# A change to a kernel

A Trainium2 kernel in Tile for eight cores. Each change is traced through the code before it is run; then its result is given, and at the end why.

## The reference

~~~python
import numpy as np
import jax
import jax.numpy as jnp
def _softmax(x, axis=-1):
    return jax.nn.softmax(x, axis=axis)
def _gelu(x):
    return jax.nn.gelu(x, approximate=True)
def _silu(x):
    return jax.nn.silu(x)
def _sigmoid(x):
    return jax.nn.sigmoid(x)
def _layernorm(x, axis=-1, eps=1e-05):
    m = jnp.mean(x, axis=axis, keepdims=True)
    v = jnp.var(x, axis=axis, keepdims=True)
    return (x - m) / jnp.sqrt(v + eps)
def _scatter_add(tgt, idx, src, axis=0):
    return tgt.at[idx].add(src)
def _segment_sum(src, seg, n):
    return jax.ops.segment_sum(src, seg, n)
kernel_name = 'mk_adaln_d1_jaxref_r4_543b01'
def setup_float32(seed: int=0):
    np.random.seed(seed)
    _w = jnp.asarray
    def _L0_attn_setup():
        import jax, jax.numpy as jnp
        import numpy as np
        B, L, D, DIN, S, R, K = (2, 256, 256, 512, 16, 64, 4)
        key = jax.random.key(0)
        ks = jax.random.split(key, 8)
        f = lambda k, sh, sc: jax.random.normal(k, sh, jnp.float32) * sc
        return {'x': f(ks[0], (B, L, D), 1.0), 'norm_w': jnp.ones((D,), jnp.float32), 'W_in': f(ks[1], (D, 2 * DIN), D ** (-0.5)), 'conv_w': f(ks[2], (DIN, 1, K), 0.5), 'conv_b': jnp.zeros((DIN,), jnp.float32), 'W_x': f(ks[3], (DIN, R + 2 * S), DIN ** (-0.5)), 'W_dt': f(ks[4], (R, DIN), R ** (-0.5)), 'b_dt': f(ks[5], (DIN,), 0.1), 'A_log': jnp.log(jnp.broadcast_to(jnp.arange(1, S + 1, dtype=jnp.float32), (DIN, S))), 'D_skip': jnp.ones((DIN,), jnp.float32), 'W_out': f(ks[6], (DIN, D), DIN ** (-0.5))}
    _L0_attn_in = _L0_attn_setup()
    def _L0_ffn_setup():
        import jax, jax.numpy as jnp
        import numpy as np
        E, K, D, F = (8, 2, 256, 1024)
        EPS = 1e-06
        B, S = (2, 256)
        key = jax.random.key(0)
        ks = jax.random.split(key, 6)
        s_in = 1.0 / np.sqrt(D)
        s_mid = 1.0 / np.sqrt(F)
        return {'x': jax.random.normal(ks[0], (B, S, D), dtype=jnp.float32), 'Wg': jax.random.normal(ks[1], (D, E), dtype=jnp.float32) * s_in, 'gamma': jnp.ones((E, D), dtype=jnp.float32), 'beta': jnp.zeros((E, D), dtype=jnp.float32), 'W1': jax.random.normal(ks[2], (E, D, F), dtype=jnp.float32) * s_in, 'b1': jnp.zeros((E, F), dtype=jnp.float32), 'W2': jax.random.normal(ks[3], (E, F, D), dtype=jnp.float32) * s_mid, 'b2': jnp.zeros((E, D), dtype=jnp.float32)}
    _L0_ffn_in = _L0_ffn_setup()
    _L0_c = _w((lambda *s: np.random.randn(*s).astype(np.float32) * 0.05)(8, 256))
    _L0_wmod = _w((lambda *s: np.random.randn(*s).astype(np.float32) * 0.05)(256, 6 * 256) * 256 ** (-0.5))
    _d = {'L0_attn_x': _L0_attn_in['x'], 'L0_attn_norm_w': _L0_attn_in['norm_w'], 'L0_attn_W_in': _L0_attn_in['W_in'], 'L0_attn_conv_w': _L0_attn_in['conv_w'], 'L0_attn_conv_b': _L0_attn_in['conv_b'], 'L0_attn_W_x': _L0_attn_in['W_x'], 'L0_attn_W_dt': _L0_attn_in['W_dt'], 'L0_attn_b_dt': _L0_attn_in['b_dt'], 'L0_attn_A_log': _L0_attn_in['A_log'], 'L0_attn_D_skip': _L0_attn_in['D_skip'], 'L0_attn_W_out': _L0_attn_in['W_out'], 'L0_ffn_Wg': _L0_ffn_in['Wg'], 'L0_ffn_gamma': _L0_ffn_in['gamma'], 'L0_ffn_beta': _L0_ffn_in['beta'], 'L0_ffn_W1': _L0_ffn_in['W1'], 'L0_ffn_b1': _L0_ffn_in['b1'], 'L0_ffn_W2': _L0_ffn_in['W2'], 'L0_ffn_b2': _L0_ffn_in['b2'], 'L0_c': _L0_c, 'L0_wmod': _L0_wmod}
    _x0 = _d['L0_attn_x']
    _d['L0_attn_x'] = jax.random.normal(jax.random.fold_in(jax.random.key(0), 1), (8, 512, 256), dtype=_x0.dtype)
    del _x0
    return _d
def reference_float32(L0_attn_x, L0_attn_norm_w, L0_attn_W_in, L0_attn_conv_w, L0_attn_conv_b, L0_attn_W_x, L0_attn_W_dt, L0_attn_b_dt, L0_attn_A_log, L0_attn_D_skip, L0_attn_W_out, L0_ffn_Wg, L0_ffn_gamma, L0_ffn_beta, L0_ffn_W1, L0_ffn_b1, L0_ffn_W2, L0_ffn_b2, L0_c, L0_wmod):
    def _L0_attn_ref(x, norm_w, W_in, conv_w, conv_b, W_x, W_dt, b_dt, A_log, D_skip, W_out):
        import jax, jax.numpy as jnp
        import numpy as np
        B, L, D, DIN, S, R, K = (2, 256, 256, 512, 16, 64, 4)
        eps = 1e-05
        xn = x * jax.lax.rsqrt(jnp.mean(x * x, axis=-1, keepdims=True) + eps) * norm_w
        xz = xn @ W_in
        xi, z = jnp.split(xz, 2, axis=-1)
        xt = jnp.transpose(xi, (0, 2, 1))
        xc = jax.lax.conv_general_dilated(xt, conv_w, (1,), [(K - 1, 0)], feature_group_count=DIN)
        xc = jnp.transpose(xc, (0, 2, 1)) + conv_b
        xc = jax.nn.silu(xc)
        xd = xc @ W_x
        dt, Bm, Cm = jnp.split(xd, [R, R + S], axis=-1)
        dt = jax.nn.softplus(dt @ W_dt + b_dt)
        A = -jnp.exp(A_log)
        dA = jnp.exp(dt[..., None] * A)
        dBu = (dt * xc)[..., None] * Bm[:, :, None, :]
        def comb(c1, c2):
            a1, b1 = c1
            a2, b2 = c2
            return (a1 * a2, a2 * b1 + b2)
        _, h = jax.lax.associative_scan(comb, (dA, dBu), axis=1)
        y = jnp.einsum('blds,bls->bld', h, Cm) + D_skip * xc
        y = y * jax.nn.silu(z)
        return x + y @ W_out
    def _L0_ffn_ref(x, Wg, gamma, beta, W1, b1, W2, b2):
        import jax, jax.numpy as jnp
        import numpy as np
        E, K, D, F = (8, 2, 256, 1024)
        EPS = 1e-06
        B, S = (2, 256)
        orig_shape = x.shape
        xf = x.reshape(-1, orig_shape[-1])
        scores = xf @ Wg
        w, idx = jax.lax.top_k(scores, K)
        w = jax.nn.softmax(w, axis=-1)
        mu = jnp.mean(xf, axis=-1, keepdims=True)
        var = jnp.var(xf, axis=-1, keepdims=True)
        xhat = (xf - mu) * jax.lax.rsqrt(var + EPS)
        normed = xhat[None, :, :] * gamma[:, None, :] + beta[:, None, :]
        h = jax.nn.relu(jnp.einsum('end,edf->enf', normed, W1) + b1[:, None, :])
        out = jnp.einsum('enf,efd->end', h, W2) + b2[:, None, :] + xf[None, :, :]
        cw = jnp.sum(w[..., None] * jax.nn.one_hot(idx, E, dtype=w.dtype), axis=1)
        y = jnp.einsum('ne,end->nd', cw, out)
        return y.reshape(orig_shape)
    x = L0_attn_x
    mod = (_silu(L0_c) @ L0_wmod).reshape(L0_c.shape[0], 6, 1, -1)
    sa, ca, ga, sb, cb, gb = (mod[:, 0], mod[:, 1], mod[:, 2], mod[:, 3], mod[:, 4], mod[:, 5])
    ga = (2 * (ga >= 0) - 1) * jnp.maximum(jnp.abs(ga), 0.25)
    gb = (2 * (gb >= 0) - 1) * jnp.maximum(jnp.abs(gb), 0.25)
    h = _layernorm(x, axis=-1) * (1 + ca) + sa
    x = x + ga * _L0_attn_ref(h, L0_attn_norm_w, L0_attn_W_in, L0_attn_conv_w, L0_attn_conv_b, L0_attn_W_x, L0_attn_W_dt, L0_attn_b_dt, L0_attn_A_log, L0_attn_D_skip, L0_attn_W_out)
    h = _layernorm(x, axis=-1) * (1 + cb) + sb
    x = x + gb * _L0_ffn_ref(h, L0_ffn_Wg, L0_ffn_gamma, L0_ffn_beta, L0_ffn_W1, L0_ffn_b1, L0_ffn_W2, L0_ffn_b2)
    return x
_drawn_inputs = setup_float32
def setup_float32(seed=0):
    import zlib
    import numpy as np
    out = dict(_drawn_inputs(seed))
    spreads = {'L0_attn_norm_w': (1.0, 0.2),
     'L0_attn_conv_b': (0.0, 0.274),
     'L0_attn_D_skip': (1.0, 0.6),
     'L0_ffn_gamma': (1.0, 0.6),
     'L0_ffn_beta': (0.0, 0.664),
     'L0_ffn_b1': (0.0, 0.644),
     'L0_ffn_b2': (0.0, 0.464)}
    factors = {'L0_attn_b_dt': 4.999}
    for name, (base, spread) in spreads.items():
        noise = np.random.default_rng([zlib.crc32(name.encode()), seed]).standard_normal(out[name].shape)
        drawn = base * np.exp(spread * noise) if base else spread * noise
        out[name] = jnp.asarray(drawn.astype(out[name].dtype))
    for name, factor in factors.items():
        out[name] = (out[name] * factor).astype(out[name].dtype)
    return out
def setup_inputs():
    return {k: jnp.asarray(v).astype(jnp.bfloat16) for k, v in setup_float32(0).items()}
def reference(**inputs):
    out = reference_float32(**{k: v.astype(jnp.float32) for k, v in inputs.items()})
    return jax.tree.map(lambda v: v.astype(jnp.bfloat16), out)
~~~

## The kernel

This version passes the check below.

~~~python
from contextlib import ExitStack
import concourse.bass as bass
import concourse.tile as tile
from concourse import mybir
F32 = mybir.dt.float32
BF = mybir.dt.bfloat16
F16 = mybir.dt.float16
ALU = mybir.AluOpType
AF = mybir.ActivationFunctionType
PSUM = bass.MemoryType.PSUM
L, D, DIN, S, R, KC = 512, 256, 512, 16, 64, 4
NE, F = 8, 1024
NF = F // 128
NT = L // 128
ND = DIN // 128
NC = 8
RX = R + 2 * S
CORES = ("core_a", "core_b", "hbm")
def input_shard_spec():
    return {
        "L0_attn_x": (CORES, None, None),
        "L0_c": (CORES, None),
        "L0_ffn_W1": (CORES, None, None),
        "L0_ffn_gamma": (CORES, None),
        "L0_ffn_beta": (CORES, None),
        "L0_ffn_b1": (CORES, None),
    }
def kernel(tc, ins, outs):
    with ExitStack() as es:
        _body(tc, ins, outs[0], es)
def _body(tc, ins, out, es):
    nc = tc.nc
    V, A, G, PE, SP = nc.vector, nc.scalar, nc.gpsimd, nc.tensor, nc.sync
    es.enter_context(nc.allow_non_contiguous_dma(reason="small vectors"))
    W = es.enter_context(tc.tile_pool(name="w", bufs=1))
    K = es.enter_context(tc.tile_pool(name="k", bufs=2))
    K1 = es.enter_context(tc.tile_pool(name="k1", bufs=1))
    K3 = es.enter_context(tc.tile_pool(name="k3", bufs=3))
    DR = es.enter_context(tc.tile_pool(name="dr", bufs=2, space=bass.MemoryType.DRAM))
    PD = es.enter_context(tc.tile_pool(name="pd", bufs=2, space=PSUM))
    PB = es.enter_context(tc.tile_pool(name="pb", bufs=1, space=PSUM))
    PZ = es.enter_context(tc.tile_pool(name="pz", bufs=2, space=PSUM))
    PS = es.enter_context(tc.tile_pool(name="ps", bufs=2, space=PSUM))
    def pd(shape=(128, 4, 128), dt=F32):
        return PD.tile(list(shape), dt, name="pd", tag="pd")
    def ps(shape=(128, 4, 128), dt=F32):
        return PS.tile(list(shape), dt, name="ps", tag="ps")
    def pz(shape=(128, 4, 128), dt=F32):
        return PZ.tile(list(shape), dt, name="pz", tag="pz")
    w1g = W.tile([128, NE, 2 * F], BF, name="w1g")
    every = [W.tile([128, NC, D], BF, name="every%d" % t) for t in range(NT)]
    def after(ins, *prev):
        for q in prev:
            tc.add_manual_dep(ins.ins, q.ins.name, mybir.DependencyInfo(mybir.DependencyClass.NoSync, mybir.DependencyReason.DATA),
                              reason="table order")
        return ins
    state = {"set": None, "users": []}
    def use_set(name):
        p = after(A.preload_act_table_set(name), *state["users"])
        state["set"], state["users"] = p, []
    def in_set(ins):
        state["users"].append(after(ins, state["set"]))
    cc = es.enter_context(tc.collective(replica_groups=[list(range(NC))], shared_outs=[w1g[:]] + [e[:] for e in every], sems=1 + NT))
    use_set("silu_and_others")
    def load(shape, src, name, eng=SP, dt=BF, pool=W, tag=None):
        t = pool.tile(shape, dt, name=name, tag=tag or name)
        eng.dma_start(t[:], src)
        return t
    x_sb = W.tile([128, NT, D], BF, name="x_sb")
    xsrc = ins["L0_attn_x"][0].rearrange("(t p) d -> p t d", p=128)
    c_sb = load([128, 2], ins["L0_c"][0].rearrange("(k p) -> p k", p=128), "c_sb")
    wmod = W.tile([128, 2, 1536], BF, name="wmod")
    wms = ins["L0_wmod"].rearrange("(k p) m -> p k m", p=128)
    SP.dma_start(wmod[:, :, 0:512], wms[:, :, 0:512])
    SP.dma_start(x_sb[:, 0, :], xsrc[:, 0, :])
    w_in = load([128, 2, 2 * DIN], ins["L0_attn_W_in"].rearrange("(k p) m -> p k m", p=128), "w_in")
    nw = load([128, 2], ins["L0_attn_norm_w"].rearrange("(k p) -> p k", p=128), "nw", A)
    cw_in = load([128, ND, KC], ins["L0_attn_conv_w"].rearrange("(k p) o t -> p k (o t)", p=128), "cw_in", A)
    cbr = load([ND, 128], ins["L0_attn_conv_b"].rearrange("(k p) -> k p", p=128), "cbr")
    w_x = load([128, ND, RX], ins["L0_attn_W_x"].rearrange("(k p) m -> p k m", p=128), "w_x")
    w_dt = load([R, DIN], ins["L0_attn_W_dt"][:, :], "w_dt")
    bdr = load([ND, 128], ins["L0_attn_b_dt"].rearrange("(k p) -> k p", p=128), "bdr")
    al = load([128, ND, S], ins["L0_attn_A_log"].rearrange("(k p) s -> p k s", p=128), "al")
    SP.dma_start(x_sb[:, 1:, :], xsrc[:, 1:, :])
    w1 = load([128, 2, F], ins["L0_ffn_W1"][0].rearrange("(k p) f -> p k f", p=128), "w1")
    gam = load([128, 2], ins["L0_ffn_gamma"][0].rearrange("(k p) -> p k", p=128), "gam")
    bet = load([128, 2], ins["L0_ffn_beta"][0].rearrange("(k p) -> p k", p=128), "bet")
    b1 = load([1, F], ins["L0_ffn_b1"][:, :], "b1")
    dsk = load([128, ND], ins["L0_attn_D_skip"].rearrange("(k p) -> p k", p=128), "dsk")
    SP.dma_start(wmod[:, :, 512:], wms[:, :, 512:])
    w_out = load([128, ND, D], ins["L0_attn_W_out"].rearrange("(k p) m -> p k m", p=128), "w_out")
    wg = load([128, 2, NE], ins["L0_ffn_Wg"].rearrange("(k p) e -> p k e", p=128), "wg")
    b2 = load([NE, D], ins["L0_ffn_b2"][:, :], "b2")
    w2 = []
    def load_w2(tag):
        e = len(w2)
        w2.append(load([128, NF, D], ins["L0_ffn_W2"][e].rearrange("(k p) d -> p k d", p=128), "w2_%d" % e, tag=tag))
    for e in range(4):
        load_w2("w2_%d" % e)
    ones = W.tile([128, 128], F32, name="ones")
    V.memset(ones[:], 1.0)
    mhalf = W.tile([128, 3], F32, name="mhalf")
    V.memset(mhalf[:], -0.5)
    eps5 = W.tile([128, 1], F32, name="eps5")
    V.memset(eps5[:], 1e-5)
    eps6 = W.tile([128, 1], F32, name="eps6")
    V.memset(eps6[:], 1e-6)
    ind = W.tile([ND, ND, 128], BF, name="ind")
    G.affine_select(out=ind[:], in_=ones[0:ND, :].unsqueeze(1).to_broadcast([ND, ND, 128]), compare_op=ALU.is_equal, fill=0.0, base=0,
                    pattern=[[-1, ND], [0, 128]], channel_multiplier=1)
    inv = W.tile([1, 128], BF, name="inv")
    V.memset(inv[:], 1.0 / D)
    ident_f = W.tile([128, 128], F32, name="ident_f")
    G.affine_select(out=ident_f[:], in_=ones[:], compare_op=ALU.is_equal, fill=0.0, base=0, pattern=[[-1, 128]], channel_multiplier=1)
    ident = W.tile([128, 128], BF, name="ident")
    V.tensor_copy(ident[:], ident_f[:])
    xi = W.tile([128, ND, L + KC - 1], BF, name="xi")
    G.memset(xi[:, :, 0:KC - 1], 0.0)
    def diag(dst, col, n):
        G.affine_select(out=dst, in_=col.unsqueeze(2).to_broadcast([128, n, 128]), compare_op=ALU.is_equal, fill=0.0, base=0,
                        pattern=[[0, n], [-1, 128]], channel_multiplier=1)
    th_c = W.tile([128, 2], F32, name="th_c")
    in_set(A.activation(th_c[:], c_sb[:], AF.Tanh, scale=0.5))
    sc = W.tile([128, 2], F32, name="sc")
    V.scalar_tensor_tensor(sc[:], th_c[:], 1.0, c_sb[:], ALU.add, ALU.mult)
    scf = K1.tile([128, 2, 128], F32, name="scf", tag="ot")
    scr = W.tile([128, 4, 128], BF, name="scr")
    for k in range(2):
        V.tensor_scalar(scf[:, k, :], ones[:], sc[:, k:k + 1], 0.5, ALU.mult, ALU.mult)
    V.tensor_copy(scr[:, 0:2, :], scf[:])
    V.tensor_sub(scr[:, 2:4, :], scf[:], scr[:, 0:2, :])
    mod = W.tile([128, 4, D], F32, name="mod")
    def modrows(j):
        p = PB.tile([128, 512], F32, name="pacc" if j == 2 else "py")
        for k in range(4):
            PE.matmul(p[:], scr[:, k, :], wmod[:, k % 2, j * 512:(j + 1) * 512], start=(k == 0), stop=(k == 3))
        return p
    p = modrows(0)
    sa = W.tile([128, D], F32, name="sa")
    ca1 = W.tile([128, D], F32, name="ca1")
    V.tensor_scalar_add(ca1[:], p[:, D:], 1.0)
    A.copy(sa[:], p[:, 0:D])
    win = W.tile([128, 2, 2 * DIN], BF, name="win")
    nw32 = W.tile([128, 2], F32, name="nw32")
    V.tensor_copy(nw32[:], nw[:])
    for k in range(2):
        A.activation(win[:, k, :], w_in[:, k, :], AF.Copy, scale=nw32[:, k:k + 1])
    cdiag = W.tile([128, ND * KC, 128], BF, name="cdiag")
    diag(cdiag[:], cw_in[:].rearrange("p a b -> p (a b)"), ND * KC)
    Aneg = W.tile([128, ND, S], F32, name="Aneg")
    xnT = W.tile([128, 2, L], BF, name="xnT")
    hga = W.tile([128, NT, D], F32, name="hga")
    szg = W.tile([128, NT, ND, 128], BF, name="szg")
    xc = W.tile([128, NT, ND, 128], BF, name="xc")
    xd = W.tile([RX, L], BF, name="xd")
    dts, uTs = {}, {}
    tsl = lambda t: slice(t * 128, (t + 1) * 128)
    def pre_ln(t0, t1):
        n = t1 - t0
        mv = K.tile([128, 3, 2], F32, name="mv1")
        for t in range(t0, t1):
            st = K.tile([128, 6], F32, name="st1")
            V.bn_stats(st[:], x_sb[:, t, :])
            V.bn_aggr(mv[:, t - t0, :], st[:])
        rs = K.tile([128, 3], F32, name="rs1")
        V.tensor_scalar_add(rs[:, 0:n], mv[:, 0:n, 1], 1e-5)
        G.tensor_tensor(rs[:, 0:n], rs[:, 0:n], mhalf[:, 0:n], ALU.pow)
        yield
        ss = K.tile([128, 3], F32, name="ss1")
        for t in range(t0, t1):
            j = t - t0
            xh = K1.tile([128, D], F32, name="xh1")
            V.tensor_scalar(xh[:], x_sb[:, t, :], mv[:, j, 0:1], rs[:, j:j + 1], ALU.subtract, ALU.mult)
            V.tensor_mul(xh[:], xh[:], ca1[:])
            V.tensor_add(hga[:, t, :], xh[:], sa[:])
            sq = K1.tile([128, D], BF, name="sq1")
            A.activation(sq[:], hga[:, t, :], AF.Square, accum_out=ss[:, j:j + 1])
            yield
        V.tensor_scalar(ss[:, 0:n], ss[:, 0:n], 1.0 / D, 1e-5, ALU.mult, ALU.add)
        G.tensor_tensor(ss[:, 0:n], ss[:, 0:n], mhalf[:, 0:n], ALU.pow)
        for t in range(t0, t1):
            xn = K1.tile([128, D], BF, name="xn1")
            V.tensor_scalar_mul(xn[:], hga[:, t, :], ss[:, t - t0:t - t0 + 1])
            p = (pz if t else ps)([128, 2, 128], BF)
            for k in range(2):
                PE.transpose(p[:, k, :], xn[:, k * 128:(k + 1) * 128], ident[:])
            V.tensor_copy(xnT[:, :, tsl(t)], p[:])
            yield
    def proj_x(t, pool):
        p = pool()
        for k in range(ND):
            for j in range(2):
                PE.matmul(p[:, k, :], win[:, j, tsl(k)], xnT[:, j, tsl(t)], start=(j == 0), stop=(j == 1))
        return p
    def put_x(t, p):
        A.copy(xi[:, :, KC - 1 + t * 128:KC - 1 + (t + 1) * 128], p[:])
    def proj_z(t, pool):
        p = pool()
        for k in range(ND):
            for j in range(2):
                PE.matmul(p[:, k, :], win[:, j, DIN + k * 128:DIN + (k + 1) * 128], xnT[:, j, tsl(t)], start=(j == 0), stop=(j == 1))
        return p
    def conv(t, pool):
        p = pool()
        PE.matmul(p[:], cbr[:], ind[:], start=True, stop=False)
        for k in range(ND):
            for j in range(KC):
                PE.matmul(p[:, k, :], cdiag[:, k * KC + j, :], xi[:, k, t * 128 + j:t * 128 + j + 128], start=False, stop=(k == ND - 1 and j == KC - 1))
        return p
    def silu(dst, p):
        in_set(A.activation(dst, p[:], AF.Silu))
    def pre_dt(t):
        p = ps([RX, 128])
        for k in range(ND):
            PE.matmul(p[:], w_x[:, k, :], xc[:, t, k, :], start=(k == 0), stop=(k == ND - 1))
        yield
        V.tensor_copy(xd[:, tsl(t)], p[:])
        p = ps()
        PE.matmul(p[:], bdr[:], ind[:], start=True, stop=False)
        yield
        for k in range(ND):
            PE.matmul(p[:, k, :], w_dt[:, tsl(k)], xd[0:R, tsl(t)], start=False, stop=(k == ND - 1))
        p2 = ps([128, S])
        PE.matmul(p2[:], xd[:, tsl(t)], ident[0:RX, R:R + S], start=True, stop=True)
        crep = creps[t] = K.tile([128, S, 128], BF, name="crep")
        cd = DR.tile([S, 128], BF, name="cd")
        SP.dma_start(cd[:], xd[R + S:R + 2 * S, tsl(t)])
        SP.dma_start(crep[:], cd[:].unsqueeze(0).to_broadcast([128, S, 128]))
        yield
        bt = K1.tile([128, S], BF, name="bt")
        V.tensor_copy(bt[:], p2[:])
        xm = K1.tile([128, ND, 128], F32, name="xm")
        V.tensor_scalar_min(xm[:], p[:], 40.0)
        yield
        A.activation(xm[:], xm[:], AF.Exp)
        in_set(A.activation(xm[:], xm[:], AF.Ln, bias=ones[:, 0:1]))
        bd = bds[t] = K.tile([128, S, 128], BF, name="bd")
        diag(bd[:], bt[:], S)
        yield
        dt = dts[t] = K.tile([128, ND, 128], F32, name="dt")
        V.tensor_max(dt[:], p[:], xm[:])
        u = K1.tile([128, ND, 128], BF, name="u")
        V.tensor_mul(u[:], dt[:], xc[:, t])
        yield
        p = ps([128, ND, 128], BF)
        for k in range(ND):
            PE.transpose(p[:, k, :], u[:, k, :], ident[:])
        yield
        uTs[t] = K.tile([128, DIN], BF, name="uT")
        V.tensor_copy(uTs[t][:], p[:].rearrange("p k d -> p (k d)"))
        yield
    bds, creps = {}, {}
    hls, dAs, crs, pys, pds, hss, hcs = {}, {}, {}, {}, {}, {}, {}
    def exps(g):
        i, q = divmod(g, 4)
        t, k = divmod(i, ND)
        if q == 0:
            dAs[i] = K3.tile([128, S, 128], F16, name="dA")
        dA = dAs[i]
        for s in range(q * 4, q * 4 + 4):
            A.activation(dA[:, s, :], dts[t][:, k, :], AF.Exp, scale=Aneg[:, k, s:s + 1])
    def first(g):
        i, q = divmod(g, 4)
        t, k = divmod(i, ND)
        dA = dAs[i]
        if t == 0:
            V.memset(dA[:, q * 4:q * 4 + 4, 0:1], 0.0)
        elif q == 3:
            crs[i] = K.tile([128, S], BF, name="cr")
            V.tensor_mul(crs[i][:], dA[:, :, 0], hls[t - 1, k][:])
            V.memset(dA[:, :, 0:1], 0.0)
    def dbu(g):
        i, q = divmod(g, 4)
        t, k = divmod(i, ND)
        qs = slice(q * 4, q * 4 + 4)
        p = pds[g] = pd()
        PE.matmul(p[:], uTs[t][:, tsl(k)], bds[t][:, qs, :], start=True, stop=(t == 0))
        if t > 0:
            PE.matmul(p[:, :, 0], ident[:], crs[i][:, qs], start=False, stop=True)
    def scan(g):
        i, q = divmod(g, 4)
        t, k = divmod(i, ND)
        if q % 2 == 0:
            hss[g // 2] = K3.tile([128, 8, 128], BF, name="hs")
        hs = hss[g // 2]
        a = (q % 2) * 4
        V.tensor_tensor_scan(hs[:, a:a + 4, :].rearrange("p a b -> p (a b)"), dAs[i][:, q * 4:q * 4 + 4, :].rearrange("p a b -> p (a b)"),
                             pds[g][:].rearrange("p a b -> p (a b)"), 0.0, ALU.mult, ALU.add)
    def hmulc(m):
        i, q = divmod(m, 2)
        t, k = divmod(i, ND)
        hs = hss[m]
        if t < NT - 1:
            if q == 0:
                hls[t, k] = K.tile([128, S], BF, name="hl%d" % k)
            G.tensor_copy(hls[t, k][:, q * 8:q * 8 + 8], hs[:, :, 127])
        hc = hcs[m] = K3.tile([128, 8, 128], BF, name="hc")
        (V if m >= NG // 2 - 2 else G).tensor_mul(hc[:], hs[:], creps[t][:, q * 8:q * 8 + 8, :])
    def ysum(m):
        i, q = divmod(m, 2)
        t, k = divmod(i, ND)
        if k == 0 and q == 0:
            pys[t] = PB.tile([128, ND, 128], F32, name="py")
        py = pys[t]
        if q == 0:
            PE.matmul(py[:, k, :], ddiag[:, k, :], xc[:, t, k, :], start=True, stop=False)
        for s in range(8):
            PE.matmul(py[:, k, :], ident[:], hcs[m][:, s, :], start=False, stop=(q == 1 and s == 7))
    x1s, h2s, xes, cwTs, r2s = {}, {}, {}, {}, {}
    def rstd(var, eps, name):
        r = K.tile([128, 1], F32, name=name)
        in_set(A.activation(r[:], var, AF.Ln, bias=eps[:]))
        A.activation(r[:], r[:], AF.Exp, scale=-0.5)
        return r
    def post(t):
        yg = K1.tile([128, ND, 128], BF, name="yg")
        V.tensor_mul(yg[:], pys[t][:], szg[:, t])
        yield
        po = ps([128, D])
        for k in range(ND):
            PE.matmul(po[:], yg[:, k, :], w_out[:, k, :], start=(k == 0), stop=(k == ND - 1))
        yield
        x1 = K.tile([128, D], F32, name="x1")
        V.tensor_add(x1[:], po[:], hga[:, t, :])
        st = K1.tile([128, 6], F32, name="st2")
        mv = K.tile([128, 2], F32, name="mv2")
        V.bn_stats(st[:], x1[:])
        V.bn_aggr(mv[:], st[:])
        yield
        rs = rstd(mv[:, 1:2], eps5, "rs2")
        yield
        h2 = K1.tile([128, D], F32, name="h2")
        V.tensor_scalar(h2[:], x1[:], mv[:, 0:1], rs[:], ALU.subtract, ALU.mult)
        E2 = V
        E2.tensor_mul(h2[:], h2[:], cb1)
        E2.tensor_add(h2[:], h2[:], sb)
        yield
        p = ps([128, 2, 128])
        for k in range(2):
            PE.transpose(p[:, k, :], h2[:, tsl(k)], ident_f[:])
        st = K.tile([128, 6], F32, name="st3")
        mv = K.tile([128, 2], F32, name="mv3")
        V.bn_stats(st[:], h2[:])
        V.bn_aggr(mv[:], st[:])
        yield
        h2T = K1.tile([128, 2, 128], F32, name="h2T")
        V.tensor_copy(h2T[:], p[:])
        rs3 = rstd(mv[:, 1:2], eps6, "rs3")
        yield
        p = ps([128, NE])
        for k in range(2):
            PE.matmul(p[:], h2T[:, k, :], wg32[:, k, :], start=(k == 0), stop=(k == 1))
        xh3 = K1.tile([128, D], F32, name="xh3")
        V.tensor_scalar(xh3[:], h2[:], mv[:, 0:1], rs3[:], ALU.subtract, ALU.mult)
        xp = K1.tile([128, D], BF, name="xp")
        V.tensor_scalar_add(xp[:], xh3[:], 1.0)
        yield
        scs = K1.tile([128, NE], F32, name="scs")
        V.tensor_copy(scs[:], p[:])
        m8 = K.tile([128, 8], F32, name="m8")
        V.max(m8[:], scs[:])
        nm = K.tile([128, 1], F32, name="nm")
        V.tensor_scalar_mul(nm[:], m8[:, 0:1], -1.0)
        yield
        ex = K.tile([128, NE], F32, name="ex")
        A.activation(ex[:], scs[:], AF.Exp, bias=nm[:])
        yield
        sm = K.tile([128, 1], F32, name="sm")
        V.scalar_tensor_tensor(ex[:], scs[:], m8[:, 1:2], ex[:], ALU.is_ge, ALU.mult, accum_out=sm[:])
        V.reciprocal(sm[:], sm[:])
        cw = K.tile([128, NE], BF, name="cw")
        V.tensor_scalar_mul(cw[:], ex[:], sm[:])
        yield
        dg = K1.tile([128, NE, 128], BF, name="dg")
        diag(dg[:], cw[:], NE)
        p = ps([NE, 128])
        PE.matmul(p[:], cw[:], ident[:], start=True, stop=True)
        yield
        cwT = K.tile([NE, 128], BF, name="cwT")
        V.tensor_copy(cwT[:], p[:])
        xe = K.tile([128, 2, NE, 128], BF, name="xe")
        xes[t], cwTs[t], r2s[t] = xe, cwT, x1
        for q in range(2):
            pp = [ps(), ps()]
            for k in range(2):
                PE.matmul(pp[k][:], xp[:, tsl(k)], dg[:, q * 4:q * 4 + 4, :], start=True, stop=True)
            yield
            V.tensor_copy(xe[:, 0, q * 4:q * 4 + 4, :], pp[0][:])
            A.copy(xe[:, 1, q * 4:q * 4 + 4, :], pp[1][:])
            if q == 0:
                if t == 0:
                    cc.wait_inc(cc.sems[0], 16, acquire=[w1g[:]])
                moe_q.append(moe(t))
            yield
        G.tensor_mul(h2[:], h2[:], gb)
        G.tensor_add(x1[:], h2[:], x1[:])
        yield
    paccs, moe_q = {}, []
    def moe(t):
        pacc, xe = PB.tile([128, D], F32, name="pacc"), xes[t]
        def second(m, hb):
            e, q = divmod(m, 2)
            for j in range(4):
                ft = q * 4 + j
                PE.matmul(pacc[:], hb[:, j, :], w2[e][:, ft, :], start=False, stop=(e == NE - 1 and ft == NF - 1))
        def relu(m):
            hb = hbs[m] = K3.tile([128, 4, 128], BF, name="hb")
            A.activation(hb[:], pm.pop(m)[:], AF.Relu)
        pm, hbs, n = {}, {}, 2 * NE
        for m in range(n + 2):
            if m < n:
                e, q = divmod(m, 2)
                p = pm[m] = pz()
                for j in range(4):
                    ft = q * 4 + j
                    for k in range(2):
                        PE.matmul(p[:, j, :], w1g[:, e, k * F + ft * 128:k * F + (ft + 1) * 128], xe[:, k, e, :], start=(k == 0), stop=(k == 1))
            if 0 < m <= n:
                relu(m - 1)
            if m == 2:
                PE.matmul(pacc[:], cwTs[t][:], b2[:], start=True, stop=False)
            if m > 1:
                second(m - 2, hbs[m - 2])
            yield
        paccs[t] = pacc
        fin(t)
        yield
    def fin(t):
        ot = K1.tile([128, D], F32, name="ot")
        FE = V if t == NT - 1 else G
        V.tensor_mul(ot[:], paccs[t][:], gb)
        ob = K.tile([128, D], BF, name="ob")
        FE.tensor_add(ob[:], ot[:], r2s[t][:])
        cc.remote_dma_broadcast_einops(every[t][:], ob[:], remote_sem=cc.sems[1 + t], repeat="R p f -> S p R f")
    def put(t):
        cc.wait_inc(cc.sems[1 + t], 16, acquire=[every[t][:]])
        SP.dma_start(out[:, tsl(t), :].rearrange("r p d -> p r d"), every[t][:])
    sb, cb1, ga, gb = mod[:, 1, :], mod[:, 2, :], mod[:, 0, :], mod[:, 3, :]
    wg32 = W.tile([128, 2, NE], F32, name="wg32")
    def fold_m():
        gam32 = W.tile([128, 2], F32, name="gam32")
        V.tensor_copy(gam32[:], gam[:])
        bmg = W.tile([128, 2], F32, name="bmg")
        V.tensor_sub(bmg[:], bet[:], gam32[:])
        V.tensor_scalar_mul(bmg[:], bmg[:], 1.0 / D)
        mfold = W.tile([128, 2, 2, 128], BF, name="mfold")
        for kp in range(2):
            for k in range(2):
                if k == kp:
                    V.tensor_scalar(mfold[:, kp, k, :], ident_f[:], gam32[:, k:k + 1], bmg[:, k:k + 1], ALU.mult, ALU.add)
                else:
                    V.tensor_scalar_mul(mfold[:, kp, k, :], ones[:], bmg[:, kp:kp + 1])
        yield
        folds.append(mfold)
    folds = []
    def fold_w1():
        mfold = folds[0]
        w1m = K1.tile([128, 2, F], BF, name="w1m", tag="win_raw")
        for k in range(2):
            for hf in range(2):
                p = pz([128, 512])
                sl = slice(hf * 512, hf * 512 + 512)
                for kp in range(2):
                    PE.matmul(p[:], mfold[:, kp, k, :], w1[:, kp, sl], start=(kp == 0), stop=False)
                PE.matmul(p[:], inv[:], b1[:, sl], start=False, stop=True)
                yield
                if hf:
                    A.copy(w1m[:, k, sl], p[:])
                else:
                    V.tensor_copy(w1m[:, k, sl], p[:])
                yield
        cc.remote_dma_broadcast_einops(w1g[:], w1m[:].rearrange("p k f -> p (k f)"), remote_sem=cc.sems[0], repeat="R p f -> S p R f")
        load_w2("w1")
        yield
    def mod_rest():
        for j in (1, 2):
            p = modrows(j)
            A.copy(mod[:, 2 * j - 2:2 * j, :], p[:].rearrange("p (a d) -> p a d", a=2))
            yield
        V.tensor_scalar_add(cb1, cb1, 1.0)
    def clampgate(g):
        sg = K1.tile([128, D], F32, name="cgs", tag="xh3")
        V.tensor_scalar(sg[:], g, 0.0, 2.0, ALU.is_ge, ALU.mult)
        ab = K1.tile([128, D], F32, name="cga", tag="ot")
        V.scalar_tensor_tensor(ab[:], g, -1.0, g, ALU.mult, ALU.max)
        V.tensor_scalar_max(ab[:], ab[:], 0.25)
        V.scalar_tensor_tensor(g, sg[:], -1.0, ab[:], ALU.add, ALU.mult)
    def gates():
        for tag in ("wmod", "cdiag", "win"):
            load_w2(tag)
        clampgate(ga)
        yield
        clampgate(gb)
        yield
        for k in range(ND):
            V.tensor_mul(w_out[:, k, :], w_out[:, k, :], ga)
            yield
        V.tensor_copy(wg32[:], wg[:])
    def hga_rest(t):
        G.tensor_mul(hga[:, t, :], hga[:, t, :], ga)
        yield
        G.tensor_add(hga[:, t, :], hga[:, t, :], x_sb[:, t, :])
        yield
    def run(*gens):
        for g in gens:
            for _ in g:
                pass
    def chain(*gens):
        for g in gens:
            yield from g
    warm = W.tile([128, 512], BF, name="warm")
    V.memset(warm[:], 0.0)
    wp = pd()
    with tc.high_priority(offset=-3000):
        for _ in range(24):
            PE.matmul(wp[:], warm[:, 0:128], warm[:], start=True, stop=True)
    with tc.high_priority(offset=-250):
        run(mod_rest(), fold_m())
    dskb = W.tile([128, ND], BF, name="dskb")
    V.tensor_copy(dskb[:], dsk[:])
    ddiag = W.tile([128, ND, 128], BF, name="ddiag")
    diag(ddiag[:], dskb[:], ND)
    LA, NG = 6, 64
    run(pre_ln(0, 1))
    p = proj_x(0, ps)
    put_x(0, p)
    pc = conv(0, ps)
    silu(xc[:, 0], pc)
    pzz = proj_z(0, ps)
    silu(szg[:, 0], pzz)
    run(pre_ln(1, NT))
    for t in range(1, NT):
        put_x(t, proj_x(t, pz))
    use_set("natural_log_exp_and_others")
    in_set(A.activation(Aneg[:], al[:], AF.Exp))
    V.tensor_scalar_mul(Aneg[:], Aneg[:], -1.0)
    with tc.high_priority(offset=300):
        run(pre_dt(0))
    dbu(0)
    for g in range(LA):
        exps(g)
    pcs, pzs = {}, {}
    for t, pool in ((1, pz), (2, ps), (3, None)):
        pcs[t] = conv(t, pool or (lambda: PB.tile([128, ND, 128], F32, name="pacc")))
        pzs[t] = proj_z(t, pool or (lambda: PB.tile([128, ND, 128], F32, name="py")))
    E = mybir.EngineType
    es.enter_context(tc.manual_schedule(engines={E.PE, E.Activation, E.DVE, E.Pool}))
    use_set("silu_and_others")
    for t in range(1, NT):
        silu(xc[:, t], pcs[t])
    for t in range(1, NT):
        silu(szg[:, t], pzs[t])
    use_set("natural_log_exp_and_others")
    sides = [(1, gates()), (5, pre_dt(1)), (8, fold_w1()), (0, hga_rest(0)), (17, pre_dt(2)), (24, hga_rest(1)), (33, pre_dt(3)), (40, hga_rest(2)), (44, hga_rest(3))]
    post_q = iter(())
    credit = 0.0
    def step_side(g):
        while sides and sides[0][0] <= g:
            try:
                next(sides[0][1])
                return
            except StopIteration:
                sides.pop(0)
    def step_moe():
        while moe_q:
            try:
                next(moe_q[0])
                return
            except StopIteration:
                moe_q.pop(0)
    ne, nf = LA, 0
    def more_exps(n, cap):
        nonlocal ne
        while n and ne < min(cap, NG) and ne // 16 in dts and not (ne // 16 > 0 and ne // 16 not in uTs):
            exps(ne)
            ne += 1
            n -= 1
    def more_first(upto):
        nonlocal nf
        while nf < upto:
            first(nf)
            nf += 1
    for g in range(NG):
        ready = ne
        step_side(g)
        next(post_q, None)
        if g + 1 < NG:
            if g >= 15 and nf < (g + 1) // 4 * 4 + 4:
                run(*([x[1] for x in sides[:1]] if (g + 1) // 16 not in uTs else []))
                more_exps(4, (g + 1) // 4 * 4 + 4)
                more_first((g + 1) // 4 * 4 + 4)
            dbu(g + 1)
        more_exps(1, g + LA + 1)
        more_first(ready if g > 12 else g + 1)
        scan(g)
        if g % 3 == 2:
            more_exps(1, g + LA + 1)
        if g < 16:
            step_side(g)
        next(post_q, None)
        if g % 2:
            hmulc(g // 2)
            if g >= 3:
                m = g // 2 - 1
                ysum(m)
                if m % 8 == 7:
                    run(post_q)
                    post_q = post(m // 8)
        credit += 1.05
        while credit >= 1:
            credit -= 1
            step_moe()
    run(post_q)
    step_moe()
    step_moe()
    ysum(NG // 2 - 1)
    post_q = post(NT - 1)
    n = 0
    while next(post_q, 1) != 1:
        n += 1
        if n % 3:
            step_moe()
    while moe_q:
        step_moe()
    for t in range(NT):
        put(t)
~~~

## The check

Each version is built for the chip and then run in the instruction-level simulator with its race detector on. The run must end, and the outputs must be finite and agree with the reference within bounds. A version can fail by a data race, a semaphore race, a deadlock, NaN or inf, wrong values, a read of memory that it has not written, or a refusal by the build. The simulator fills memory that was never written with NaN and refuses most reads of bytes that still belong to an earlier tile. Tile gives a tile its slot at its first write; tiles of one tag take their slots in the order in which the code first writes them, while other ready work may be reordered; a deadlock over slots is found when the kernel is built.

## Change 1, to the kernel above

~~~diff
--- before.py
+++ after.py
@@ -237,6 +237,9 @@
         bd = bds[t] = K.tile([128, S, 128], BF, name="bd")
         diag(bd[:], bt[:], S)
         yield
+        if t == 1:
+            yield
+            yield
         dt = dts[t] = K.tile([128, ND, 128], F32, name="dt")
         V.tensor_max(dt[:], p[:], xm[:])
         u = K1.tile([128, ND, 128], BF, name="u")
@@ -462,7 +465,9 @@
                 sl = slice(hf * 512, hf * 512 + 512)
                 for kp in range(2):
                     PE.matmul(p[:], mfold[:, kp, k, :], w1[:, kp, sl], start=(kp == 0), stop=False)
+                    yield
                 PE.matmul(p[:], inv[:], b1[:, sl], start=False, stop=True)
+                yield
                 yield
                 if hf:
                     A.copy(w1m[:, k, sl], p[:])
~~~

### Trace

1. Hunks.
- Hunk 1, `pre_dt`: for t == 1, two bare `yield`s between `diag(bd[:], bt[:], S)` and the `dt` tile. The `ps` tile `p` and `xm` stay live longer.
- Hunk 2, `fold_w1`: a `yield` after each `mfold` matmul and one after the `inv` matmul. The `pz` tile stays open across them.
- No shape, tag, operand or semaphore value changes. Only the emission order in the g loop moves.

2. Yield counts. `gates` has 6. `pre_dt` had 8 and has 10 for t = 1. `fold_w1` had 2 per (k, hf), so 8 plus the last, 9; it now has 2+1+1+1 = 5 per trip, so 20 plus the last, 21. `hga_rest` has 2.

3. Old pace. `step_side` runs twice per g below 16, then once. `gates` takes g=1..3 and ends at 4. `pre_dt(1)` takes g=5..8. `fold_w1` runs g=9..13. `hga_rest(0)` starts in the second call of g=13 and finishes at g=14.

4. New pace. `pre_dt(1)` takes g=5..9, `uTs[1]` being set in the second call of g=9. `fold_w1` takes yields 1,2 at g=10 and reaches 11,12 at g=15; then one per g, 13 at g=16 and 21 at g=24. At g=25 it is popped, and `hga_rest(0)` emits its multiply; its add comes at g=26. `pre_dt(2)` begins at g=27.

5. Does late `pre_dt(1)` starve the scan? At g=9 the cap `g + LA + 1` is 16, so `exps(16)` is not asked for before g=10, when `uTs[1]` exists. Fine.

6. Does the w1g wait still follow the send? `post(0)` is made at g=17 (m=7), and is stepped twice per g from 18. Its yields 13 and 14 fall at g=24, and `cc.wait_inc(cc.sems[0], 16, acquire=[w1g[:]])` stands before yield 14. `step_side(24)` comes first in that trip and emits the broadcast and `load_w2("w1")`. The send precedes the wait by a hair; `moe(0)` then finds all eight `w2` entries.

7. Does `x1` of tile 0 see the finished `hga`? `post(0)` at g=18 emits `yg` and `po`. At g=19 its first call emits `V.tensor_add(x1[:], po[:], hga[:, t, :])`. The sides at g=19 are at fold yield 16. The writes `G.tensor_tensor`-side, namely `G.tensor_mul(hga[:, t, :], hga[:, t, :], ga)` and the `x_sb` add, are emitted only at g=25 and 26. So `x1` reads `hga[:, 0]` as `pre_ln` left it: h itself. The reference needs x + ga·h + ga·(y @ W_out), with ga already folded into `w_out`. Tile 0 instead gets h + ga·(y @ W_out).

8. A correction to step 7's wording: both later writes are `G.tensor_mul` and `G.tensor_add`. Are they a race with the read? They follow it in program order, and Tile tracks write-after-read, so they wait for it. The result is deterministic and finite.

9. Size of the error. The modulation is small (0.05-scale weights), so h is about layernorm(x), close to x for normal draws, but the ga·h term is missing, with |ga| at least 0.25. `x1` is off by about 0.25 of h, feeding `h2`, the expert choice and the final `r2s` addition, for 128 of each core's 512 rows.

10. `pre_dt(2)`: its five steps at g=27..31, then `run(*sides[:1])` at g=31 finishes it, since 2 is not in `uTs`. `more_exps(4, 36)` and `more_first(36)` follow before `dbu(32)`. `hls[1, 0]` was written from m=8,9 at g=17,19. Nothing missing.

11. Tiles 1 to 3: `hga_rest(1)` at g=32,33, before `post(1)` reads at g=35. `pre_dt(3)` runs g=34..41, before its need at g=47; `hga_rest(2)` at g=42,43 and `hga_rest(3)` at 44,45 precede their readers.

12. Could the two `ps` slots cycle? With `pre_dt(3)` one g later, the g=36 transposes wait for `bt`'s copy, at g=37 on the Vector queue. That copy needs only the earlier `p2` matmul, and the Vector work before it needs nothing behind the transposes. At g=40 `pp[1]` waits for the copy of `pp[0]` in the same trip, which is likewise reachable. `fold_w1`'s `pz` tiles close by g=24, before `moe(0)` opens its own.

13. Weighing: the slot and semaphore questions close. The early read of `hga[:, 0]` is certain on every schedule, since the dependence follows program order. The forecast is finite, wrong rows in the first tile of each core.

Verdict before the run: it gives wrong values (chance of passing: 4 in 100).

### Result

The version gave wrong values.

~~~text
AssertionError: relative error 1.306398e-01 > 2e-2
assert 0.13063977214355324 < 0.02
~~~

## Trying a fix

Steps 4 and 7 found this fault: relative error 1.306398e-01 against 2e-2 is tile 0's `x1` reading `hga[:, 0]` at g=19, while `hga_rest(0)` waits behind `fold_w1` until g=25 and 26. A repair must emit it earlier without moving the broadcast past the wait at g=24. Directly behind `gates` it uses two idle calls.

~~~diff
--- before.py
+++ after.py
@@ -557,5 +557,5 @@
         silu(szg[:, t], pzs[t])
     use_set("natural_log_exp_and_others")
-    sides = [(1, gates()), (5, pre_dt(1)), (8, fold_w1()), (0, hga_rest(0)), (17, pre_dt(2)), (24, hga_rest(1)), (33, pre_dt(3)), (40, hga_rest(2)), (44, hga_rest(3))]
+    sides = [(1, gates()), (0, hga_rest(0)), (5, pre_dt(1)), (8, fold_w1()), (17, pre_dt(2)), (24, hga_rest(1)), (33, pre_dt(3)), (40, hga_rest(2)), (44, hga_rest(3))]
     post_q = iter(())
     credit = 0.0
~~~

`gates` is popped in the first call of g=4, so both Pool writes of `hga[:, 0]` fall there, after the clamp of `ga` and long before g=19. `pre_dt(1)` and `fold_w1` keep their places, and the send still precedes the wait at g=24. `pre_dt(2)` now starts at g=25, so its `ps` tile meets the last `pp` pair of `post(0)`; `pp[1]` waits for the copy of `pp[0]` in the same trip, which needs only earlier matmuls. A slot cycle is unlikely. Chance of passing: 93 in 100.

The patched version passed the check.

The patched version passed, which confirms the order repair; it was not run on a chip. The patch cures the fault and keeps both hunks. It gives up no yield of the change, only the two trips by which `hga_rest(0)` held back `pre_dt(2)`. Another place is the `m % 8 == 7` branch, draining `hga_rest(0)` before `post(0)` is made at g=17. Neither hunk was tested alone.

## Why change 1 failed

The rule comes from the code. In the g loop, whichever of `x1` and `hga_rest(0)` is emitted first fixes which bytes of `hga[:, 0]` the add reads, and Tile's dependence tracking preserves that order. Before the change the short fold protected these lines, with both updates out by g=14. A chip would compute the same wrong rows, because the instruction stream itself is wrong.

The trace in hindsight. The forecast was right, and by the true cause. Step 7 decided it, on the counts of steps 2 to 4, and these hold when recounted. So do the counts of step 6 for the send and the wait, and those of steps 10 and 11 for `pre_dt(2)` and `pre_dt(3)`.

Step 8's reading, deterministic and not a race, is borne out by the value error alone. The failing run reached its comparison, so the slot doubts of step 12 and the order of send and wait in step 6 did not stop it. The patched version passed with both hunks in place, so the check found no second fault once this one was gone; the patch also starts `pre_dt(2)` at g=25 and not at g=27.

To carry over. When yields are added to one generator in a serial side queue, recount the trip at which each generator behind it last writes what the reader needs, and compare it with the trip that emits the reader. Tile keeps the emission order of dependent accesses, so a late in-place update gives wrong values and no race.
